# A change to a kernel

A Trainium2 kernel in raw Bass. Each change is traced through the code before it is run; then its result is given, and at the end why.

## The inputs

The reference program's inputs, by name, type and shape:

~~~text
x: float32 [4, 512, 128]
cond_1024: float32 [4, 128]
ctx_1024: float32 [4, 77, 128]
L0_xcond_attn1_wq: float32 [128, 1024]
L0_xcond_attn1_wk: float32 [128, 1024]
L0_xcond_attn1_wv: float32 [128, 1024]
L0_xcond_attn1_wo: float32 [1024, 128]
L0_xcond_attn1_bo: float32 [128]
L0_xcond_attn2_wq: float32 [128, 1024]
L0_xcond_attn2_wk: float32 [128, 1024]
L0_xcond_attn2_wv: float32 [128, 1024]
L0_xcond_attn2_wo: float32 [1024, 128]
L0_xcond_attn2_bo: float32 [128]
L0_xcond_ff_w1: float32 [128, 1024]
L0_xcond_ff_b1: float32 [1024]
L0_xcond_ff_w2: float32 [512, 128]
L0_xcond_ff_b2: float32 [128]
L0_xcond_norm1_w: float32 [128, 256]
L0_xcond_norm1_b: float32 [256]
L0_xcond_norm2_w: float32 [128, 256]
L0_xcond_norm2_b: float32 [256]
L0_xcond_norm3_w: float32 [128, 256]
L0_xcond_norm3_b: float32 [256]
L0_ffn_ln_g: float32 [128]
L0_ffn_ln_b: float32 [128]
L0_ffn_Wq: float32 [128, 1024]
L0_ffn_Wk: float32 [128, 1024]
L0_ffn_Wv: float32 [128, 1024]
L0_ffn_q_scale: float32 [16, 1, 64]
L0_ffn_k_scale: float32 [16, 1, 64]
L0_ffn_Wo: float32 [1024, 128]
L0_ffn_gate_w: float32 [128, 8]
L0_ffn_gate_b: float32 [8]
L0_ffn_w1: float32 [8, 128, 512]
L0_ffn_b1: float32 [8, 512]
L0_ffn_w2: float32 [8, 512, 128]
L0_ffn_b2: float32 [8, 128]
L1_xcond_W: float32 [128, 128]
L1_xcond_kernel: float32 [256, 384]
L1_xcond_recurrent_kernel: float32 [128, 384]
L1_xcond_bias: float32 [384]
L1_ffn_gate_w: float32 [8, 128]
L1_ffn_w1: float32 [8, 128, 512]
L1_ffn_w2: float32 [8, 512, 128]
~~~

## The kernel

This version passes the check below. Parts that the changes do not touch are left out, as marked.

~~~python
import math
from contextlib import ExitStack
import concourse.bass as bass
from concourse import mybir
F32 = mybir.dt.float32
BF16 = mybir.dt.bfloat16
U32 = mybir.dt.uint32
ALU = mybir.AluOpType
ACT = mybir.ActivationFunctionType
AX = mybir.AxisListType
P = 128
B = 4
S = 512
NT = S // P
CTX = 77
CPAD = 96
NP = 8
HD = 64
E = 8
FC = 4
# ... lines 21 to 28 left out
LATE = {"masks": 2 * P, "ones_half": P, "cond_t": B, "norm_w": 6 * P, "norm_b": 6, "ctx_t": B * CPAD, "ctx_k": 3 * P,
        "bo1_rows": P, "bo2_rows": P, "ffb2_rows": P, "ln_cols": 2, "g_rows": P, "b_rows": P, "qk_gain": 2 * NP,
# ... lines 31 to 35 left out
def layer_norm(nc, ln, name, src, eps_sb, ident, rows_out=None, cols_out=None, scale=None, shift=None,
               add_to=None, gain_rows=None, bias_rows=None, per=NT):
    n_tiles = B * per
    with ExitStack() as ctx:
# ... lines 40 to 42 left out
        std, rstd = sb("std", [P, n_tiles]), sb("rstd", [P, n_tiles])
        xn = rows_out if gain_rows is None and rows_out is not None else sb("xn", [P, n_tiles, P])
# ... lines 45 to 49 left out
        def _(dve):
# ... lines 51 to 56 left out
            last.then_inc(ln["aggr"].sem, 1)
            wait(dve, "sqrt", 1)
            dve.reciprocal(rstd[:], std[:]).then_inc(ln["rstd"].sem, 1)
            wait(dve, "rstd", 1)
            for b in range(B):
                for i in range(b * per, (b + 1) * per):
                    last = dve.tensor_scalar(xn[:, i, :], src[:, i // per * NT + i % per, :], mv[:, i, 0:1], rstd[:, i:i + 1], ALU.subtract,
                                             ALU.mult)
                last.then_inc(ln["xn"].sem, 1)
            if gain_rows is not None:
                wait(dve, "xn", B)
                dve.tensor_tensor(xn[:], xn[:], gain_rows, ALU.mult).then_inc(ln["gained"].sem, 1)
                wait(dve, "gained", 1)
                dve.tensor_tensor(xn[:], xn[:], bias_rows, ALU.add).then_inc(ln["biased"].sem, 1)
                wait(dve, "biased", 1)
                dve.tensor_tensor(rows_out[:], xn[:], add_to[:], ALU.add)
        @block.scalar
        def _(act):
            wait(act, "aggr", 1)
            act.activation(std[:], mv[:, :, 1], ACT.Sqrt, bias=eps_sb).then_inc(ln["sqrt"].sem, 1)
            if cols_out is not None:
                for b in range(B):
                    wait(act, "turned", b + 1)
                    act.activation(cols_out(b), tp[b][:, 0:per * P], ACT.Identity, bias=shift(b), scale=scale(b))
        if cols_out is not None:
            @block.tensor
            def _(pe):
                for b in range(B):
                    wait(pe, "xn", b + 1)
                    for j in range(per):
                        last = pe.transpose(tp[b][:, j * P:(j + 1) * P], xn[:, b * per + j, :], ident)
                    last.then_inc(ln["turned"].sem, 1)
    for what, n in (("stats", 1), ("aggr", 1), ("sqrt", 1), ("rstd", 1), ("xn", B), ("turned", B * (cols_out is not None)),
                    ("gained", gain_rows is not None), ("biased", gain_rows is not None)):
# ... lines 91 to 97 left out
def turns(eng, turn):
    for pair in range(NP):
        turn(pair)
def attention(nc, spent, name, h_cols, y, wqkv, wo, ident, out_bias=None, masks=None, norm=None, q_scale=1.0, on_pool=None):
    causal = masks is not None
    U = 2 * NT
# ... lines 104 to 111 left out
    with ExitStack() as ctx:
# ... lines 113 to 142 left out
        def _(sp):
            def turn(pair):
# ... lines 145 to 148 left out
            turns(sp, turn)
        @block.tensor
        def _(pe):
# ... lines 152 to 213 left out
            def turn(pair):
                for b in range(B):
                    it = pair * B + b
                    first = isinstance(pair, int) and it == 0
# ... lines 218 to 220 left out
                    if first:
# ... lines 222 to 224 left out
                    if norm is not None:
                        project_v(it, b)
                        if not first:
# ... lines 228 to 230 left out
                    if norm is None:
                        project_v(it, b)
                        if not first:
# ... lines 234 to 248 left out
            turns(pe, turn)
            project_out(NP * B - 1, NP - 1)
        @block.scalar
        def _(act):
# ... lines 253 to 283 left out
            def turn(pair):
# ... lines 285 to 317 left out
            turns(act, turn)
        @block.vector
        def _(dve):
# ... lines 321 to 340 left out
            def turn(pair):
                for b in range(B):
                    it = pair * B + b
                    first = isinstance(pair, int) and it == 0
# ... lines 345 to 351 left out
                    if not first:
# ... lines 353 to 376 left out
            turns(dve, turn)
            add_out(NP * B - 1, B - 1)
def first_causal(nc, spent, name, h_cols, y, wqkv, wo, ident, masks, norm, q_scale, kc, vc):
    U = 2 * B
# ... lines 381 to 667 left out
def context_attention(nc, spent, name, h_cols, y, keys, outs, s_outs, ident, out_bias):
# ... lines 669 to 672 left out
    with ExitStack() as ctx:
# ... lines 674 to 683 left out
        s_sc, s_top, s_shift, s_exp, s_total, s_rt, s_pn, s_pt, s_pte, s_po, s_y, s_y0, s_pad = (
            sem(n) for n in ("sc", "top", "shift", "exp", "total", "rt", "pn", "pt", "pte", "po", "y", "y0", "pad"))
# ... lines 686 to 695 left out
        def _(pe):
            def scores(i):
                for half in range(2):
                    u = 2 * i + half
                    wait_positive(pe, s_shift, u - 1)
# ... lines 701 to 732 left out
        def _(act):
            act.preload_act_table_set("natural_log_exp_and_others")
            for i in range(NTT + 2):
                if i < NTT:
                    for u in (2 * i, 2 * i + 1):
                        act.wait_ge(s_shift, u + 1)
# ... lines 739 to 756 left out
        def _(dve):
# ... lines 758 to 760 left out
            def shift(u):
# ... lines 762 to 764 left out
                dve.tensor_tensor(banks(shifted[:, u % 2, :]), scored(u), by_head, ALU.subtract).then_inc(s_shift, 1)
# ... lines 766 to 778 left out
            for u in range(2 * NTT + 2):
# ... lines 780 to 783 left out
                if u < 2 * NTT:
                    shift(u)
# ... lines 786 to 856 left out
def first_experts(nc, spent, name, h_cols, acc, gates, w1, b1, w2):
    RING = 3
    with ExitStack() as ctx:
# ... lines 860 to 868 left out
        s_up, s_gelu, s_down, s_acc = sem("up"), sem("gelu"), sem("down"), sem("acc")
# ... lines 870 to 879 left out
        def _(pe):
# ... lines 881 to 886 left out
            def second_product(e):
                wait_positive(pe, s_acc, e - 1)
# ... lines 889 to 908 left out
        def _(dve):
            for e in range(E):
                dve.wait_ge(s_down, e + 1)
                wait_positive(dve, s_acc, e)
# ... lines 913 to 916 left out
                last.then_inc(s_acc, 1)
def best_experts(nc, name, h_cols, h_rows, acc, gw, ident, numbers, scratch, w1, w2):
    NTT, UNITS, RING = B * NT, E * B, 8
    with ExitStack() as ctx:
# ... lines 921 to 936 left out
        first, turned, up, down = pb("first"), pb("turned"), pb("up"), pb("down")
        sums = [pb(f"sums{b}") for b in range(B)]
        s_w, s_fetch = [sem(f"w{k}") for k in range(2)], [sem(f"fetch{k}") for k in range(RING)]
        (s_copy, s_fill, s_numbers, s_lg, s_step, s_exp, s_tiles, s_tp, s_best, s_places, s_float, s_lists, s_slots, s_turn, s_tokens, s_up, s_gelu,
         s_down, s_result, s_spread, s_sums) = (
            sem(n) for n in ("copy", "fill", "numbers", "lg", "step", "exp", "tiles", "tp", "best", "places", "float", "lists", "slots", "turn", "tokens",
# ... lines 943 to 953 left out
        def _(pool):
            pool.wait_ge(s_copy, 16)
            pool.wait_ge(s_slots, B)
            for i, e, b in units:
                wait_positive(pool, s_turn, i - RING + 1)
# ... lines 959 to 962 left out
        def _(pe):
# ... lines 964 to 966 left out
            def turn_tokens(i, e, b):
                pe.wait_ge(s_fetch[i % RING], 16 * (i // RING + 1))
                wait_positive(pe, s_tokens, i - 1)
                pe.transpose(turned[:, i % 2 * P:i % 2 * P + P], fetched[:, i % RING, :], ident).then_inc(s_turn, 1)
# ... lines 971 to 991 left out
            for i in range(NTT):
                last = pe.matmul(first[:, i * E:(i + 1) * E], h_cols[:, i * P:(i + 1) * P], gw, start=True, stop=True)
# ... lines 994 to 1025 left out
        def _(dve):
            def spread_of(x):
                return x[:].rearrange("p (t a) -> p t a", a=1).broadcast_to([P, NTT, E])
            def take_tokens(i, e, b):
                dve.wait_ge(s_turn, i + 1)
# ... lines 1031 to 1045 left out
            dve.tensor_copy(logits[:], first[:, 0:NTT * E].rearrange("p (t e) -> p t e", e=E)).then_inc(s_step, 1)
# ... lines 1047 to 1174 left out
def recurrence(nc, x_t, score_w, gate_w, h_w, x_w, mask_l, mask_r, spread, h0_t, later):
    with ExitStack() as ctx:
# ... lines 1177 to 1184 left out
        def late_sem(n):
            return ctx.enter_context(nc.semaphore(f"bg_{n}"))
# ... lines 1187 to 1193 left out
        fill = sb("fill", 2 * P, BF16)
        ps_sg, ps_own, ps_tz = pb("ps_sg"), pb("ps_own"), pb("ps_tz")
        ps_s, ps_g, ps_t, ps_z = ps_sg[:, 0:P], ps_sg[:, P:2 * P], ps_tz[:, 0:P], ps_tz[:, P:2 * P]
        (s_init, s_load, s_table, s_score, s_ownmm, s_total, s_rcmm, s_zmm, s_max, s_exp, s_pt, s_rt, s_own, s_prer, s_thr, s_prez,
         s_thz, s_u, s_cin, s_cand, s_tz, s_onez, s_tc, s_h, s_olds, s_hist) = (
            sem(n) for n in ("init", "load", "table", "score", "ownmm", "total", "rcmm", "zmm", "max", "exp", "pt", "rt", "own",
                             "prer", "thr", "prez", "thz", "u", "cin", "cand", "tz", "onez", "tc", "h", "olds", "hist"))
        h_cols, x, y, g_rows, b_rows, gain, bias, ident = (later[n] for n in (
            "h_cols", "x", "y", "g_rows", "b_rows", "gain", "bias", "ident"))
        w1, b1, w2, wqkv, wo, kc, vc, masks, qk_gain, gw, gb_rows, b2 = (later[n] for n in (
            "w1", "b1", "w2", "wqkv", "wo", "kc", "vc", "masks", "qk_gain", "gate_w", "gate_b_rows", "b2"))
        bk_in, bk_pair, bk_turn, bk_out = pb("bg_in"), [pb("bg_pair0"), pb("bg_pair1")], pb("bg_turn"), pb("bg_out")
        RING = 3
        w1_sb, w2_sb, b1_sb = tile("w1", RING, FC * P), tile("w2", RING, FC, P), tile("b1", E, FC)
        u, sq, hid = tile("u", 3, S), tile("sq", 2, S), tile("hid", 2, S)
        half_gates = tile("half_gates", B * NT * E)
        s_w = [late_sem(f"w{i}") for i in range(RING)]
        s_b1, s_up, s_bu, s_bsq, s_poly, s_arg, s_bth, s_hid, s_down, s_acc = (
            late_sem(n) for n in ("b1", "up", "u", "sq", "poly", "arg", "th", "hid", "down", "acc"))
        xn = tile("xn", B, P)
        stats, mv, var, rstd, nshift, power = (tile(n, *k) for n, k in (
            ("stats", (B, 6)), ("mv", (B, 2)), ("var", (B,)), ("rstd", (B,)), ("shift", (B,)), ("power", (B,))))
# ... lines 1216 to 1223 stand in the diff
        qk_sq, ss, rn, rows = tile("qk_sq", 4, HD), tile("ss", 4), tile("rn", 4), tile("rows", 2 * P)
        q_sb, k_own, v_own = tile("q", P), tile("k_own", P), tile("v_own", 3, P)
        probs, o_sb = tile("probs", 2, S), tile("o", P)
        amax, asum, arsum, q_gain10, inverse = tile("amax", 2), tile("asum", 2), tile("arsum", 2), tile("q_gain10", NP), tile("inverse", 1)
        s_wa = [late_sem(f"wa{i}") for i in range(2)]
        (s_pj, s_asq, s_ss, s_av, s_rn, s_rows, s_qkt, s_aq, s_asc, s_amax, s_aexp, s_art, s_apn, s_apt, s_apte, s_val, s_oe, s_awo, s_add) = (
            late_sem(n) for n in ("pj", "asq", "ss", "av", "rn", "rows", "qkt", "aq", "asc", "amax", "aexp", "art", "apn", "apt", "apte",
                                  "val", "oe", "awo", "add"))
        block = ctx.enter_context(nc.Block())
        n_init = 16
        history = x_t
        C, U = E * FC, NP * B
        PACE = {1: 2, 2: 2, 3: 3}
# ... lines 1237 to 1251 stand in the diff
            return states[:, at + 2:at + 3 * B:3]
        def own_tiles(of, g):
            return of[:].rearrange("p (b t) d -> p b t d", t=NT)[:, :, g, :]
        def source(norm):
            return own_tiles(x if norm[1] == "i" else y, norm[0])
        def turned_probs(g, m):
            return u[:, 0:2, :] if PACE[g] == 2 and m % 2 else hid[:]
        def qk_bank(g):
            return bk_out if PACE[g] == 2 else bk_turn
        def chunks_at(t, first):
            for g, at in EXPERTS.items():
                if 0 <= t - at - first < C:
                    yield g, t - at - first, (g - 1) * C + t - at - first
        def units_at(t, stage):
            for g, at in ATTENTION.items():
                n, rest = divmod(t - at - STAGES[PACE[g]][stage], PACE[g])
                if rest == 0 and 0 <= n < U:
                    yield g, n, (g - 1) * U + n
        def norms_at(t, first):
            for at, norm in enumerate(NORMS):
                if t == FIRST[norm] + first:
                    yield at, norm
        def gating_at(t, first):
            for at, g in enumerate(GATING):
                if t == GATING[g] + first:
                    yield at, g
        def experts_at(t, first):
            for g, at in EXPERTS.items():
                e, rest = divmod(t - at - first, FC)
                if rest == 0 and 0 <= e < E:
                    yield g, e, (g - 1) * E + e
# ... lines 1283 to 1301 left out
        def _(pe):
# ... lines 1303 to 1312 left out
            def up(g, n, m):
                e, f = m // FC, n % FC
                wait_positive(pe, s_bu, m)
                if n == 0:
                    pe.wait_ge(s_rows, g * U)
                    pe.wait_ge(s_av, g * U)
                    pe.wait_ge(s_cols, g)
# ... lines 1320 to 1322 left out
            def down(g, n, m, half):
                e, f = m // FC, n % FC
                pe.wait_ge(s_hid, m + 1)
                if f == 0:
                    wait_positive(pe, s_acc, (e - 1) * B)
# ... lines 1328 to 1334 left out
            def project(g, n, m):
# ... lines 1336 to 1339 left out
                wait_positive(pe, s_bu, (g - 1) * C)
# ... lines 1341 to 1343 left out
            def turn_qk(g, n, m):
                pe.wait_ge(s_rows, m + 1)
                if PACE[g] == 2:
                    wait_positive(pe, s_add, m - 3)
                else:
                    wait_positive(pe, s_apte, 2 * (m - 2) + 2)
                    wait_positive(pe, s_xt, turned)
                wait_positive(pe, s_hid, (g - 1) * C)
# ... lines 1352 to 1354 left out
            def scores(g, n, m):
# ... lines 1356 to 1359 left out
                wait_positive(pe, s_acc, (g - 1) * E * B)
# ... lines 1361 to 1370 left out
            def turn_probs(g, n, m, j):
# ... lines 1372 to 1374 left out
                wait_positive(pe, s_xt, turned)
                if PACE[g] == 3 and j == 0:
# ... lines 1377 to 1381 left out
            def values(g, n, m):
# ... lines 1383 to 1386 left out
                if PACE[g] == 2:
# ... lines 1388 to 1395 left out
            def project_out(g, n, m):
                pe.wait_ge(s_oe, m + 1)
                pe.matmul(bk_out[:, P:2 * P], o_sb[:], wo_sb[:, m // B % 2, :], start=True, stop=True).then_inc(s_awo, 1)
            def turn_rows(at, norm):
                nonlocal turned
                pe.wait_ge(s_norm, B * at + B)
                pe.wait_ge(s_apte, taken)
                pe.wait_ge(s_aq, (taken + 1) // 2)
                if norm[1] == "i":
                    pe.wait_ge(s_hid, norm[0] * C)
                    turned += 1
                for j in range(B):
                    last = pe.transpose(bk_turn[:, j * P:(j + 1) * P], xn[:, j, :], ident)
                last.then_inc(s_turn, 1)
            def gate_logits(at, g):
                pe.wait_ge(s_cols, g)
                pe.wait_ge(s_aexp, 2 * g * U)
                for j in range(B):
                    last = pe.matmul(bk_pair[1][:, j * E:(j + 1) * E], tokens[:, j, g * P:(g + 1) * P], gw, start=True, stop=True)
                last.then_inc(s_lg, 1)
            def turn_gates(at, g):
                pe.wait_ge(s_gate, at + 1)
# ... lines 1418 to 1426 stand in the diff
                busy = False
                for g, n, m in chunks_at(t, 4):
                    down(g, n, m, 1)
                    busy = True
                for g, n, m in units_at(t, "turn"):
                    turn_qk(g, n, m)
                    busy = True
                for j in range(2):
# ... lines 1435 to 1440 stand in the diff
            def before_scores(t):
                busy = False
                for g, n, m in chunks_at(t, 0):
                    up(g, n, m)
                    busy = True
                for g, n, m in chunks_at(t, 3):
                    down(g, n, m, 0)
                    busy = True
                for g, n, m in units_at(t, "project"):
                    project(g, n, m)
                    busy = True
                for g, n, m in units_at(t, "out"):
                    project_out(g, n, m)
                    busy = True
                for g, n, m in units_at(t, "scores"):
                    scores(g, n, m)
                    busy = True
                for g, n, m in units_at(t, "values"):
                    values(g, n, m)
                    busy = True
                for at, norm in norms_at(t, 4):
                    if norm[1] != "h":
                        turn_rows(at, norm)
                        busy = True
                for at, g in gating_at(t, 5):
# ... lines 1466 to 1475 stand in the diff
            for t in range(S):
                if t:
                    pe.wait_ge(s_own, t)
                wait_positive(pe, s_xt, t // P)
                for c in range(4):
                    pe.matmul(ps_own[32 * c:32 * c + B, 0:96], x_t[:, B * t:B * (t + 1)], x_w[:, c, :], start=True, stop=False,
                              tile_position=(0, 32 * c), skip_group_check=True)
                busy = t and before_scores(t - 1)
                wait_positive(pe, s_u, t)
                pe.matmul(ps_s[:, 0:CTX + 1], mask_l, mask_r[:, 0:CTX + 1], start=True, stop=False, skip_group_check=True)
                if not busy:
                    wait_positive(pe, s_prez, t)
                    for i in range(6):
                        fill_in(2 * P, ps_tz)
                pe.wait_ge(s_h, t + 1)
                for b in range(B):
                    last = pe.matmul(ps_s[32 * b:32 * b + B, 0:CTX + 1], state(t), score_w[:, b, 0:CTX + 1], start=False, stop=True,
                                     tile_position=(0, 32 * b), skip_group_check=True)
                last.then_inc(s_score, 1)
                for c in range(4):
                    last = pe.matmul(ps_own[32 * c:32 * c + B, 0:P], state(t), h_w[:, c, :], start=False, stop=True,
                                     tile_position=(0, 32 * c), skip_group_check=True)
# ... lines 1498 to 1510 left out
        def _(act):
# ... lines 1512 to 1522 left out
                act.wait_ge(s_arg, m + 1)
                wait_positive(act, s_hid, m - 1)
                if n < 2:
                    act.wait_ge(s_add, g * U)
                act.activation((bk_turn, bk_out)[m % 2][:], sq[:, m % 2, :], ACT.Tanh).then_inc(s_bth, 1)
            def normalise(at, norm, j):
                act.wait_ge(s_rstd, 4 * at + 4)
                act.activation(xn[:, j, :], source(norm)[:, j, :], ACT.Identity, bias=nshift[:, j:j + 1],
                               scale=rstd[:, j:j + 1]).then_inc(s_norm, 1)
            def take_rows(at, norm):
                g, which = norm
                act.wait_ge(s_turn, 1 + sum(w != "h" for _, w in NORMS[:at]))
                if which == "g":
                    act.activation(tokens[:, :, g * P:(g + 1) * P], bk_turn[:].rearrange("p (b t) -> p b t", t=P), ACT.Identity,
                                   bias=bias, scale=gain).then_inc(s_cols, 1)
                else:
                    act.activation(x_t[:].rearrange("p (t b) -> p b t", b=B)[:, :, g * P:(g + 1) * P],
                                   bk_turn[:].rearrange("p (b t) -> p b t", t=P), ACT.Copy).then_inc(s_xt, 1)
            def gate_exponentials(at, g):
                act.wait_ge(s_gstep, 6 * at + 3)
                act.activation(expd[:], shifted[:], ACT.Exp).then_inc(s_gexp, 1)
            def take_gates(at, g):
# ... lines 1545 to 1551 stand in the diff
                wait_positive(act, s_ss, m)
                act.activation(qk_sq[:], bk_in[:, 0:2 * P].rearrange("p (h d) -> p h d", d=HD), ACT.Square).then_inc(s_asq, 1)
            def take_v(g, n, m):
                pair, b = divmod(n, B)
                if g == 3:
                    wait_positive(act, s_val, m - 2)
                act.activation(v_own[:, m % 3, :] if g == 3 else vc[:, pair, b, g, :], bk_in[:, 2 * P:3 * P], ACT.Copy).then_inc(s_av, 1)
            def take_qk(g, n, m):
                pair, b = divmod(n, B)
                act.wait_ge(s_qkt, m + 1)
                wait_positive(act, s_asc, 2 * m)
                act.activation(k_own[:] if g == 3 else kc[:, pair, b, g * P:(g + 1) * P], qk_bank(g)[:, P:2 * P], ACT.Copy,
                               scale=qk_gain[:, NP + pair:NP + pair + 1])
                act.activation(q_sb[:], qk_bank(g)[:, 0:P], ACT.Copy, scale=q_gain10[:, pair:pair + 1]).then_inc(s_aq, 1)
            def exponentials(g, n, m, j):
                act.wait_ge(s_amax, 2 * m + j + 1)
                wait_positive(act, s_apt, 2 * (m - 1) + j + 1)
                act.activation(probs[:, j, 0:(g + 1) * P], bk_pair[j][:, 0:(g + 1) * P], ACT.Exp, bias=amax[:, j:j + 1],
                               accum_out=asum[:, j:j + 1]).then_inc(s_aexp, 1)
            def take_turned(g, n, m, j):
                act.wait_ge(s_apt, 2 * m + j + 1)
                wait_positive(act, s_val, m - 1 if PACE[g] == 2 else m)
                if n < 2:
                    wait_positive(act, s_down, 2 * (g - 1) * C)
                act.activation(turned_probs(g, m)[:, j, 0:(g + 1) * P], bk_turn[:, 0:(g + 1) * P], ACT.Copy).then_inc(s_apte, 1)
            def take_out(g, n, m):
                act.wait_ge(s_val, m + 1)
                wait_positive(act, s_awo, m)
                act.activation(o_sb[:], bk_out[:, 0:P], ACT.Copy).then_inc(s_oe, 1)
            def after_exp(t):
                for g, n, m in chunks_at(t, 1):
                    square(g, n, m)
                for g, n, m in units_at(t, "squares"):
                    square_qk(g, n, m)
                for g, n, m in units_at(t, "turn"):
                    take_qk(g, n, m)
                for g, n, m in units_at(t, "out"):
                    take_out(g, n, m)
                for g, n, m in units_at(t, "probs0"):
                    take_turned(g, n, m, 0)
                for g, n, m in units_at(t, "exp1"):
                    if PACE[g] == 2:
                        exponentials(g, n, m, 1)
                for g, n, m in units_at(t, "probs1"):
                    if PACE[g] == 3:
                        take_turned(g, n, m, 1)
                for at, norm in norms_at(t, 3):
                    normalise(at, norm, 0)
# ... lines 1600 to 1605 stand in the diff
                for g, n, m in chunks_at(t, 0):
                    unit_input(g, n, m)
                for g, n, m in units_at(t, "squares"):
                    take_v(g, n, m)
                for g, n, m in units_at(t, "probs1"):
                    if PACE[g] == 2:
                        take_turned(g, n, m, 1)
                for g, n, m in units_at(t, "exp0"):
                    exponentials(g, n, m, 0)
                for g, n, m in units_at(t, "exp1"):
                    if PACE[g] == 3:
                        exponentials(g, n, m, 1)
                for at, norm in norms_at(t, 3):
                    normalise(at, norm, 2)
                    normalise(at, norm, 3)
# ... lines 1621 to 1628 stand in the diff
            act.wait_ge(s_b1, 16)
            act.activation(cand[:], th_r[:, 0:32], ACT.Exp).then_inc(s_table, 1)
            act.wait_ge(s_table, 1)
            for t in range(S):
                act.wait_ge(s_max, t + 1)
                act.activation(p[:, 0:CTX + 1], ps_s[:, 0:CTX + 1], ACT.Exp, bias=negmax[:, 0:1], accum_out=total[:, 0:1])\
                   .then_inc(s_exp, 1)
                after_exp(t)
                act.wait_ge(s_prer, t + 1)
                act.activation(th_r[:, 1:64:2], pre_r[:], ACT.Tanh, scale=0.5).then_inc(s_thr, 1)
                act.wait_ge(s_prez, t + 1)
                act.activation(th_z[:], pre_z[:], ACT.Tanh, scale=0.5).then_inc(s_thz, 1)
                act.wait_ge(s_cin, t + 1)
                act.activation(cand[:], c_in[:, 1:64:2], ACT.Tanh).then_inc(s_cand, 1)
                act.wait_ge(s_tz, t + 1)
                act.activation(factors[:, 2:3 * B:3], th_z_t[:, 0:B], ACT.Copy, bias=0.5, scale=-0.5).then_inc(s_onez, 1)
                after_candidate(t)
        @block.gpsimd
        def _(pool):
            def argument(g, n, m):
                pool.wait_ge(s_bsq, m + 1)
                pool.tensor_scalar(sq[:, m % 2, :], sq[:, m % 2, :], GELU_CUBE, GELU_LINEAR, ALU.mult, ALU.add).then_inc(s_poly, 1)
                pool.wait_ge(s_poly, m + 1)
                pool.tensor_tensor(sq[:, m % 2, :], sq[:, m % 2, :], u[:, m % 3, :], ALU.mult).then_inc(s_arg, 1)
            def norm_scales(at, norm):
                pool.wait_ge(s_aggr, B * at + B)
                wait_positive(pool, s_norm, B * at)
                pool.tensor_scalar(var[:], mv[:, :, 1], EPS, None, ALU.add).then_inc(s_rstd, 1)
                pool.wait_ge(s_rstd, 4 * at + 1)
                pool.tensor_tensor(rstd[:], var[:], power[:], ALU.pow).then_inc(s_rstd, 1)
                pool.wait_ge(s_rstd, 4 * at + 2)
# ... lines 1660 to 1673 stand in the diff
                wait_positive(pool, s_rows, m)
                pool.tensor_scalar(ss[:], ss[:], EPS_L2, None, ALU.add).then_inc(s_rn, 1)
                pool.wait_ge(s_rn, 2 * m + 1)
                pool.tensor_tensor(rn[:], ss[:], power[:], ALU.pow).then_inc(s_rn, 1)
            def scale_probs(g, n, m, j):
                pool.wait_ge(s_aexp, 2 * m + j + 1)
                pool.tensor_tensor(arsum[:, j:j + 1], asum[:, j:j + 1], inverse[:, 0:1], ALU.pow).then_inc(s_art, 1)
                pool.wait_ge(s_art, 2 * m + j + 1)
# ... lines 1682 to 1687 stand in the diff
                    for g, n, m in units_at(t, f"scale{j}"):
                        scale_probs(g, n, m, j)
                for g, n, m in units_at(t, "scales"):
# ... lines 1691 to 1703 stand in the diff
                pool.tensor_tensor(terms[:, 0:3 * B].rearrange("p (b k) -> p b k", k=3)[:, :, 1:3],
                                   state(t).rearrange("p (b a) -> p b a", a=1).broadcast_to([P, B, 2]),
                                   signs[:].rearrange("p (b k) -> p b k", k=2), ALU.mult).then_inc(s_olds, 1)
                if t:
                    pool.tensor_copy(history[:, (t - 1) * B:t * B], state(t)).then_inc(s_hist, 1)
                after_history(t)
            pool.wait_ge(s_h, S + 1)
            pool.tensor_copy(history[:, (S - 1) * B:S * B], state(S)).then_inc(s_hist, 1)
        @block.vector
        def _(dve):
            def hidden(g, n, m):
                dve.wait_ge(s_bth, m + 1)
                wait_positive(dve, s_down, 2 * (m - 1))
                dve.scalar_tensor_tensor(out=hid[:, m % 2, :], in0=(bk_turn, bk_out)[m % 2][:], scalar=1.0, in1=u[:, m % 3, :],
                                         op0=ALU.add, op1=ALU.mult).then_inc(s_hid, 1)
            def add_expert(g, e, m, j):
                dve.wait_ge(s_down, 2 * FC * (m + 1))
                if e:
                    dve.wait_ge(s_acc, (m - 1) * B + j + 1)
                else:
                    dve.wait_ge(s_y, g)
                    dve.wait_ge(s_gstep, 6 * g)
                at = j * NT + g
                dve.scalar_tensor_tensor(out=y[:, at, :], in0=bk_pair[m % 2][:, j * P:(j + 1) * P],
                                         scalar=half_gates[:, at * E + e:at * E + e + 1], in1=y[:, at, :],
                                         op0=ALU.mult, op1=ALU.add).then_inc(s_acc, 1)
            def statistics(at, norm, j):
                g, which = norm
                if which == "g":
                    dve.wait_ge(s_add, g * U)
                elif which == "h":
                    dve.wait_ge(s_acc, g * E * B)
                else:
                    dve.wait_ge(s_x, g)
                dve.bn_stats(stats[:, j, :], source(norm)[:, j, :]).then_inc(s_stat, 1)
            def moments(at, norm, j):
                dve.wait_ge(s_stat, B * at + j + 1)
                wait_positive(dve, s_rstd, 4 * at)
                dve.bn_aggr(mv[:, j, :], stats[:, j, :]).then_inc(s_aggr, 1)
            def spread_rows(of):
                return of[:].rearrange("p (t a) -> p t a", a=1).broadcast_to([P, B, E])
            def gate_bias(at, g):
                dve.wait_ge(s_lg, at + 1)
                dve.tensor_tensor(logits[:], bk_pair[1][:, 0:B * E].rearrange("p (t e) -> p t e", e=E),
                                  gb_rows.rearrange("p (a e) -> p a e", a=1).broadcast_to([P, B, E]), ALU.add).then_inc(s_gstep, 1)
            def gate_maximum(at, g):
                dve.wait_ge(s_gstep, 6 * at + 1)
                dve.tensor_reduce(top[:], logits[:], axis=AX.X, op=ALU.max).then_inc(s_gstep, 1)
            def gate_shift(at, g):
                dve.wait_ge(s_gstep, 6 * at + 2)
                dve.tensor_tensor(shifted[:], logits[:], spread_rows(top), ALU.subtract).then_inc(s_gstep, 1)
            def gate_sums(at, g):
                dve.wait_ge(s_gexp, at + 1)
                dve.tensor_reduce(gsum[:], expd[:], axis=AX.X, op=ALU.add).then_inc(s_gstep, 1)
            def gate_reciprocals(at, g):
                dve.wait_ge(s_gstep, 6 * at + 4)
                dve.reciprocal(rgsum[:], gsum[:]).then_inc(s_gstep, 1)
            def gate_product(at, g):
                dve.wait_ge(s_gstep, 6 * at + 5)
                dve.tensor_tensor(gate[:], expd[:], spread_rows(rgsum), ALU.mult).then_inc(s_gate, 1)
            def gate_halves(at, g):
# ... lines 1765 to 1769 left out
                wait_positive(dve, s_rn, 2 * m)
                dve.tensor_reduce(ss[:], qk_sq[:], axis=AX.X, op=ALU.add).then_inc(s_ss, 1)
            def scale_rows(g, n, m):
                dve.wait_ge(s_rn, 2 * m + 2)
                dve.wait_ge(s_av, m + 1)
                wait_positive(dve, s_qkt, m)
                dve.tensor_tensor(rows[:].rearrange("p (h d) -> p h d", d=HD), bk_in[:, 0:2 * P].rearrange("p (h d) -> p h d", d=HD),
                                  rn[:].rearrange("p (h a) -> p h a", a=1).broadcast_to([P, 4, HD]), ALU.mult).then_inc(s_rows, 1)
            def maximum(g, n, m, j):
                dve.wait_ge(s_asc, 2 * m + j + 1)
                wait_positive(dve, s_aexp, 2 * (m - 1) + j + 1)
                dve.tensor_reduce(amax[:, j:j + 1], bk_pair[j][:, 0:(g + 1) * P], axis=AX.X, op=ALU.max, negate=True).then_inc(s_amax, 1)
            def add_out(g, n, m):
                pair, b = divmod(n, B)
                dve.wait_ge(s_awo, m + 1)
                at = b * NT + g
                if pair == 0:
                    dve.tensor_copy(y[:, at, :], bk_out[:, P:2 * P]).then_inc(s_add, 1)
                else:
                    dve.wait_ge(s_add, m - B + 1)
                    dve.tensor_tensor(y[:, at, :], y[:, at, :], bk_out[:, P:2 * P], ALU.add).then_inc(s_add, 1)
# ... lines 1791 to 1797 stand in the diff
                    add_out(g, n, m)
                for g, n, m in units_at(t, "max0"):
                    if PACE[g] == 3:
                        maximum(g, n, m, 0)
                for g, n, m in units_at(t, "max1"):
                    if PACE[g] == 2:
                        maximum(g, n, m, 1)
                for at, norm in norms_at(t, 0):
                    statistics(at, norm, 0)
                    statistics(at, norm, 1)
# ... lines 1808 to 1819 stand in the diff
                    if PACE[g] == 2:
                        maximum(g, n, m, 0)
                for g, n, m in units_at(t, "max1"):
                    if PACE[g] == 3:
                        maximum(g, n, m, 1)
                for at, norm in norms_at(t, 0):
                    statistics(at, norm, 2)
                    statistics(at, norm, 3)
# ... lines 1828 to 1834 stand in the diff
            dve.memset(power[:], -0.5).then_inc(s_init, 1)
            dve.memset(inverse[:], -1.0).then_inc(s_init, 1)
            dve.tensor_scalar(q_gain10[:], qk_gain[:, 0:NP], QK_SCALE, None, ALU.mult).then_inc(s_init, 1)
            dve.memset(total[:], 1.0).then_inc(s_init, 1)
            dve.memset(th_r[:], 0.0).then_inc(s_init, 1)
            dve.memset(terms[:], 0.0).then_inc(s_init, 1)
            dve.memset(factors[:, 0:3 * B:3], 0.0)
            dve.memset(factors[:, 1:3 * B:3], 1.0).then_inc(s_init, 1)
            dve.memset(signs[:, 0:2 * B:2], -1.0)
            dve.memset(signs[:, 1:2 * B:2], 1.0).then_inc(s_init, 1)
            dve.memset(fill[:], 1.0).then_inc(s_init, 1)
            dve.memset(ps_own[:], 0.0).then_inc(s_init, 1)
            dve.memset(ps_sg[:], 0.0).then_inc(s_init, 1)
            dve.memset(ps_z, 0.0)
            dve.memset(ps_t, 1.0).then_inc(s_init, 1)
            dve.memset(own[:], 0.0).then_inc(s_init, 1)
            halved = h_w[:, :, 32:64]
            dve.tensor_scalar(h_w[:, :, 96:P], h_w[:, :, 96:P], 0.5, None, ALU.mult).then_inc(s_init, 1)
            dve.tensor_scalar(halved, halved, 0.5, None, ALU.mult).then_inc(s_init, 1)
            dve.wait_ge(s_init, n_init)
            dve.wait_ge(s_load, 16)
            dve.tensor_copy(state(0), h0[:]).then_inc(s_h, 1)
# ... lines 1857 to 1926 left out
def program(nc, a, out):
    with ExitStack() as ctx:
        def sb(n, shape, dt=F32):
            return ctx.enter_context(nc.sbuf_tensor(n, shape, dt))
        ln = {n: Counted(ctx.enter_context(nc.semaphore(f"ln_{n}")))
              for n in ("stats", "aggr", "sqrt", "rstd", "xn", "turned", "gained", "biased")}
# ... lines 1933 to 1974 left out
        b_rows = c["b_rows"].rearrange("p (a d) -> p a d", a=1).broadcast_to([P, B * NT, P])
# ... lines 1976 to 1980 left out
        gain, bias = (lambda b: c["ln_cols"][:, 0:1]), (lambda b: c["ln_cols"][:, 1:2])
# ... lines 1982 to 1993 left out
        scale, shift = columns_of(0)
        layer_norm(nc, ln, "ln_b", y, eps, ident, cols_out=by_batch, scale=scale, shift=shift)
# ... lines 1996 to 2004 left out
        scale, shift = columns_of(1)
        layer_norm(nc, ln, "ln_c", y, eps, ident, cols_out=by_batch, scale=scale, shift=shift)
        context_attention(nc, spent, "cross", h_cols, y, cross_keys, cross_outs, s_outs, ident, c["bo2_rows"])
        cross.close()
        scale, shift = columns_of(2)
        layer_norm(nc, ln, "ln_d", y, eps, ident, cols_out=by_batch, scale=scale, shift=shift)
# ... lines 2011 to 2015 left out
        layer_norm(nc, ln, "ln_f", y, eps, ident, cols_out=by_batch, scale=gain, shift=bias)
        with ExitStack() as own:
# ... lines 2018 to 2022 left out
            layer_norm(nc, ln, "ln_g", y, eps, ident, scale=gain, shift=bias, per=HEAD, cols_out=lambda b: h_cols[:, b * S:b * S + HEAD * P])
# ... lines 2024 to 2027 left out
            layer_norm(nc, ln, "ln_h", y, eps, ident, rows_out=first_tiles(x), add_to=first_tiles(x), gain_rows=g_rows[:, 0:B, :],
                       bias_rows=b_rows[:, 0:B, :], per=1)
# ... lines 2030 to 2033 left out
            layer_norm(nc, ln, "ln_i", x, eps, ident, scale=one, shift=zero, per=1,
# ... lines 2035 to 2039 left out
            later = {"h_cols": h_cols[:], "x": x, "y": y, "g_rows": g_rows[:, 0:B, :],
                     "b_rows": b_rows[:, 0:B, :], "gain": c["ln_cols"][:, 0:1], "bias": c["ln_cols"][:, 1:2], "ident": ident,
# ... lines 2042 to 2046 left out
        layer_norm(nc, ln, "ln_j", x, eps, ident, rows_out=y, cols_out=by_batch, scale=one, shift=zero)
# ... lines 2048 to 2053 left out
def laid_out(np, i):
# ... lines 2055 to 2078 left out
    a["b_rows"] = np.broadcast_to(f["L0_ffn_ln_b"], (P, P))
# ... lines 2080 to 2124 left out
~~~

## The check

Each version is built for the chip and then run in the instruction-level simulator with its race detector on. The run must end, and the outputs must be finite and agree with the reference within bounds. A version can fail by a data race, a semaphore race, a deadlock, NaN or inf, wrong values, a read of memory that it has not written, or a refusal by the build. The simulator fills memory that was never written with NaN and refuses most reads of bytes that still belong to an earlier tile.

## Change 1, to the kernel above

~~~diff
--- before.py
+++ after.py
@@ -1216,8 +1216,8 @@
         logits, shifted, expd, gate = (tile(n, B, E) for n in ("logits", "shifted", "expd", "gate"))
         top, gsum, rgsum = (tile(n, B) for n in ("top", "gsum", "rgsum"))
         gates_t = ctx.enter_context(nc.sbuf_tensor("bg_gates_t", [E, B * P], F32))
-        s_stat, s_aggr, s_rstd, s_norm, s_gain, s_x, s_turn, s_cols, s_xt = (
-            late_sem(n) for n in ("stat", "aggr", "rstd", "norm", "gain", "x", "turn", "cols", "xt"))
+        s_stat, s_aggr, s_rstd, s_norm, s_gain, s_shift, s_x, s_turn, s_cols, s_xt = (
+            late_sem(n) for n in ("stat", "aggr", "rstd", "norm", "gain", "shift", "x", "turn", "cols", "xt"))
         s_lg, s_gstep, s_gexp, s_gate, s_gt, s_gte, s_b2, s_y = (
             late_sem(n) for n in ("lg", "gstep", "gexp", "gate", "gt", "gte", "b2", "y"))
         wa_sb, wo_sb = tile("wa", 2, 3, P), tile("wo", 2, P)
@@ -1237,15 +1237,15 @@
         ATTENTION, GATING, EXPERTS = {1: 0}, {}, {}
         for g in (1, 2, 3):
             if g > 1:
-                ATTENTION[g] = EXPERTS[g - 1] + C + (5 if PACE[g] == 2 else 2)
+                ATTENTION[g] = EXPERTS[g - 1] + C + (3 if PACE[g] == 2 else 1)
             GATING[g] = ATTENTION[g] + PACE[g] * (U - 1) + 10
-            EXPERTS[g] = GATING[g] + 5
+            EXPERTS[g] = GATING[g] + 7
         STAGES = {2: {"project": 0, "squares": 1, "scales": 1, "rows": 2, "turn": 2, "scores": 3, "max0": 4, "exp0": 4, "max1": 5, "exp1": 5,
                       "scale0": 5, "scale1": 6, "probs0": 6, "probs1": 7, "values": 8, "out": 9, "add": 10},
                   3: {"project": 0, "squares": 1, "scales": 2, "rows": 3, "turn": 3, "scores": 4, "max0": 5, "exp0": 5, "max1": 6, "exp1": 6,
                       "scale0": 6, "scale1": 7, "probs0": 7, "probs1": 8, "values": 8, "out": 9, "add": 10}}
         NORMS = [(g, n) for g in (1, 2, 3) for n in "ghi"]
-        FIRST = {n: {"g": GATING[n[0]], "h": EXPERTS[n[0]] + C + 7, "i": EXPERTS[n[0]] + C + 13}[n[1]] for n in NORMS}
+        FIRST = {n: {"g": GATING[n[0]], "h": EXPERTS[n[0]] + C + 5, "i": EXPERTS[n[0]] + C + 11}[n[1]] for n in NORMS}
         tokens = h_cols.rearrange("p (b s) -> p b s", s=S)
         def state(t):
             at = t % 2 * 3 * B
@@ -1418,9 +1418,9 @@
                 for j in range(B):
                     last = pe.transpose(bk_pair[1][0:E, j * P:(j + 1) * P], gate[:, j, :], ident)
                 last.then_inc(s_gt, 1)
-            def gate_biases(at, g):
+            def gate_biases(at, g, pair):
                 pe.wait_ge(s_gte, at + 1)
-                for j in range(B):
+                for j in (2 * pair, 2 * pair + 1):
                     last = pe.matmul(bk_pair[1][:, j * P:(j + 1) * P], gates_t[:, j * P:(j + 1) * P], b2, start=True, stop=True)
                 last.then_inc(s_b2, 1)
             def after_own(t):
@@ -1435,6 +1435,12 @@
                     for g, n, m in units_at(t, f"probs{j}"):
                         turn_probs(g, n, m, j)
                         busy = True
+                for at, g in gating_at(t, 9):
+                    turn_gates(at, g)
+                    busy = True
+                for at, g in gating_at(t, 10):
+                    gate_biases(at, g, 1)
+                    busy = True
                 if not busy:
                     wait_positive(pe, s_prez, t)
                     fill_in(2 * P, ps_tz)
@@ -1466,10 +1472,7 @@
                     gate_logits(at, g)
                     busy = True
                 for at, g in gating_at(t, 9):
-                    turn_gates(at, g)
-                    busy = True
-                for at, g in gating_at(t, 10):
-                    gate_biases(at, g)
+                    gate_biases(at, g, 0)
                     busy = True
                 return busy
             pe.wait_ge(s_init, n_init)
@@ -1545,7 +1548,7 @@
                 act.wait_ge(s_gt, at + 1)
                 act.activation(gates_t[:], bk_pair[1][0:E, :], ACT.Copy).then_inc(s_gte, 1)
             def take_biases(at, g):
-                act.wait_ge(s_b2, at + 1)
+                act.wait_ge(s_b2, 2 * at + 2)
                 act.activation(own_tiles(y, g), bk_pair[1][:].rearrange("p (b d) -> p b d", d=P), ACT.Copy).then_inc(s_y, 1)
             def square_qk(g, n, m):
                 act.wait_ge(s_pj, m + 1)
@@ -1600,6 +1603,8 @@
                     normalise(at, norm, 1)
                 for at, g in gating_at(t, 7):
                     gate_exponentials(at, g)
+                for at, g in gating_at(t, 9):
+                    take_gates(at, g)
             def after_candidate(t):
                 for g, n, m in chunks_at(t, 2):
                     tangent(g, n, m)
@@ -1621,8 +1626,6 @@
                 for at, norm in norms_at(t, 4):
                     if norm[1] != "h":
                         take_rows(at, norm)
-                for at, g in gating_at(t, 9):
-                    take_gates(at, g)
                 for at, g in gating_at(t, 10):
                     take_biases(at, g)
             act.wait_ge(s_init, n_init)
@@ -1660,14 +1663,14 @@
                 pool.tensor_tensor(nshift[:], mv[:, :, 0], rstd[:], ALU.mult).then_inc(s_rstd, 1)
                 pool.wait_ge(s_rstd, 4 * at + 3)
                 pool.tensor_scalar(nshift[:], nshift[:], -1.0, None, ALU.mult).then_inc(s_rstd, 1)
+            def shift_rows(at, g):
+                pool.tensor_tensor(own_tiles(x, g), own_tiles(x, g), b_rows, ALU.add).then_inc(s_shift, 1)
             def gain_rows(at, norm):
                 pool.wait_ge(s_norm, B * at + B)
                 pool.tensor_tensor(xn[:], xn[:], g_rows, ALU.mult).then_inc(s_gain, 1)
-            def shift_rows(at, norm):
-                pool.wait_ge(s_gain, 2 * norm[0] - 1)
-                pool.tensor_tensor(xn[:], xn[:], b_rows, ALU.add).then_inc(s_gain, 1)
             def add_rows(at, norm):
-                pool.wait_ge(s_gain, 2 * norm[0])
+                pool.wait_ge(s_gain, norm[0])
+                pool.wait_ge(s_shift, norm[0])
                 pool.tensor_tensor(own_tiles(x, norm[0]), own_tiles(x, norm[0]), xn[:], ALU.add).then_inc(s_x, 1)
             def qk_norms(g, n, m):
                 pool.wait_ge(s_ss, m + 1)
@@ -1682,6 +1685,14 @@
                 row = probs[:, j, 0:(g + 1) * P]
                 pool.tensor_scalar(row, row, arsum[:, j:j + 1], None, ALU.mult).then_inc(s_apn, 1)
             def after_history(t):
+                for at, norm in norms_at(t, 4):
+                    if norm[1] == "h":
+                        gain_rows(at, norm)
+                for at, norm in norms_at(t, 5):
+                    if norm[1] == "h":
+                        add_rows(at, norm)
+                for at, g in gating_at(t, 5):
+                    shift_rows(at, g)
                 for g, n, m in chunks_at(t, 2):
                     argument(g, n, m)
                 for j in range(2):
@@ -1691,13 +1702,6 @@
                     qk_norms(g, n, m)
                 for at, norm in norms_at(t, 2):
                     norm_scales(at, norm)
-                for at, norm in norms_at(t, 4):
-                    if norm[1] == "h":
-                        gain_rows(at, norm)
-                        shift_rows(at, norm)
-                for at, norm in norms_at(t, 5):
-                    if norm[1] == "h":
-                        add_rows(at, norm)
             pool.wait_ge(s_init, n_init)
             for t in range(S):
                 pool.wait_ge(s_h, t + 1)
@@ -1791,7 +1795,12 @@
             def before_maximum(t):
                 for j in range(B):
                     for g, e, m in experts_at(t, 8 + j):
-                        add_expert(g, e, m, j)
+                        if e < E - 1:
+                            add_expert(g, e, m, j)
+                for j in range(2):
+                    for g, e, m in experts_at(t, 8 + j):
+                        if e == E - 1:
+                            add_expert(g, e, m, 2 * j)
                 for g, n, m in units_at(t, "rows"):
                     scale_rows(g, n, m)
                 for g, n, m in units_at(t, "add"):
@@ -1808,12 +1817,16 @@
                 for at, norm in norms_at(t, 1):
                     moments(at, norm, 0)
                     moments(at, norm, 1)
-                for first, do in ((6, gate_bias), (7, gate_shift), (8, gate_sums), (9, gate_product)):
+                for first, do in ((6, gate_bias), (7, gate_shift), (8, gate_reciprocals), (9, gate_halves)):
                     for at, g in gating_at(t, first):
                         do(at, g)
             def before_gates(t):
                 for g, n, m in chunks_at(t, 3):
                     hidden(g, n, m)
+                for j in range(2):
+                    for g, e, m in experts_at(t, 8 + j):
+                        if e == E - 1:
+                            add_expert(g, e, m, 2 * j + 1)
                 for g, n, m in units_at(t, "squares"):
                     sum_squares(g, n, m)
                 for g, n, m in units_at(t, "max0"):
@@ -1828,7 +1841,7 @@
                 for at, norm in norms_at(t, 1):
                     moments(at, norm, 2)
                     moments(at, norm, 3)
-                for first, do in ((6, gate_maximum), (8, gate_reciprocals), (9, gate_halves)):
+                for first, do in ((6, gate_maximum), (7, gate_sums), (8, gate_product)):
                     for at, g in gating_at(t, first):
                         do(at, g)
             dve.memset(p[:], 0.0).then_inc(s_init, 1)
~~~

### Trace

1. The diff, hunk by hunk.
- Semaphores: adds `s_shift`.
- Schedule: changes `ATTENTION`, `EXPERTS` and `FIRST`.
- PE: `gate_biases` is split in two pairs on `bk_pair[1]`. `turn_gates` and pair 1 move to `after_own`, and pair 0 stays in `before_scores`.
- ACT: `take_biases` waits for `2 * at + 2`, and `take_gates` moves to `after_exp`.
- Pool: `shift_rows` now adds `b_rows` to `own_tiles(x, g)` at gating step 5 and increments `s_shift`. `gain_rows` makes one increment, and `add_rows` waits on both semaphores. The norm work moves to the front of `after_history`.
- DVE: the last expert's `add_expert` calls are spread over `before_maximum` (j = 0, 2) and `before_gates` (j = 1, 3). The gate steps are packed closer.

2. Schedule numbers, with C = 8·4 = 32 and U = 8·4 = 32.
- Before: GATING[1] = 0 + 2·31 + 10 = 72, EXPERTS[1] = 77, ATTENTION[2] = 114, GATING[2] = 186, EXPERTS[2] = 191, ATTENTION[3] = 225, GATING[3] = 328, EXPERTS[3] = 333. FIRST h = 116, 230, 372 and i = 122, 236, 378.
- After: 72, EXPERTS[1] = 79, ATTENTION[2] = 79 + 32 + 3 = 114, GATING[2] = 186, EXPERTS[2] = 193, ATTENTION[3] = 226, GATING[3] = 329, EXPERTS[3] = 336. FIRST h = 116, 230, 373 and i = 122, 236, 379.
The round-3 dates move later by one, except EXPERTS[3], which moves by three.

3. Gate chain, round 1 (at = 0). DVE runs `gate_bias` at t = 78 in `before_maximum` (gstep 1) and `gate_maximum` in `before_gates(78)` (2). At 79 `gate_shift` gives 3, ACT `gate_exponentials` runs in `after_exp(79)`, and `gate_sums` in `before_gates(79)` waits for `s_gexp` 1 and gives 4. At 80 `gate_reciprocals` gives 5 and `gate_product` gives `s_gate` 1. `gate_halves` comes at 81, with its body left out. The order of the counts agrees with each wait.

4. Do the bank accesses of the gates stay ordered? `turn_gates` in `after_own(81)` waits for `s_gate` 1. `take_gates` waits for `s_gt` 1. Both `gate_biases` halves wait for `s_gte` 1 before they overwrite `bk_pair[1]`. The two halves make `s_b2` 2 per round, and ACT waits for `2 * at + 2`, that is 2, 4, 6. The PE order is pair 0 in `before_scores(81)`, then pair 1 under `gating_at(t, 10)`, so the reader starts after both. The first expert in `bk_pair[1]` is e = 1, whose `down` comes at 79 + 4 + 3 = 86 and needs `s_hid`. That rests on an ACT `tangent` issued after `take_biases`, and ACT is strict FIFO. No conflict there.

5. The new `shift_rows` write. `own_tiles(x, 1)` is changed on Pool at t = 77. The printed readers of that x tile are `add_rows`, which waits for `s_shift` ≥ 1, and norm i, whose `statistics` wait for `s_x`. Norms g and h read y. `xn` is read by `add_rows` only after `s_gain` ≥ norm[0], with one increment per round. The operands are SBUF and the same [P, B, P] shape that `xn` had, and Pool may use SBUF. The sum x + b + g·n is the same up to rounding.

6. The last expert on DVE, round 1. `experts_at(t, first)` yields e = 7 when t − 79 − first = 28.
- `before_maximum`: `8 + 0` gives t = 115, `add_expert(..., 0)`; `8 + 1` gives t = 116, `add_expert(..., 2)`.
- `before_gates`: t = 115, j = 1; t = 116, j = 3.
Expert 6 ends at 79 + 24 + 11 = 114, so up to there `s_acc` reaches 28. After 115 it is 30, and after `before_maximum(116)`'s add it is 31. The 32nd increment sits in `before_gates(116)`.

7. Who needs 32? `FIRST[(1, "h")]` = 79 + 32 + 5 = 116. In `before_maximum(116)`, after the adds, `norms_at(t, 0)` calls `statistics(at, norm, 0)`. For which == "h" this emits `dve.wait_ge(s_acc, g * E * B)` = 32. Only 31 increments precede it on the queue. The printed `s_acc` increments all come from `add_expert` on this same DVE queue.

8. Could `before_gates(116)` be issued ahead of `before_maximum(116)`? The calls are in left-out lines. The gate chain settles it: the passing code puts `gate_bias` (first 6) in `before_maximum` and `gate_maximum` (first 6) in `before_gates`, and the latter waits for `s_gstep` `6 * at + 1`, which only the former's increment supplies. With the opposite order the passing version would stop at t = 78. So `before_maximum(t)` precedes `before_gates(t)`, and the VectorE queue is strict FIFO. The wait for 32 stands in front of the instruction that makes it 32.

9. Contrast with the old dates: e = 7 was added at 77 + 28 + 8 + j = 113 to 116, all in `before_maximum` and ahead of the statistics. The split of j = 3 into `before_gates` removed that margin. Rounds 2 and 3 show the same pattern: 193 + 28 + 9 = 230 against FIRST 230, and 336 + 28 + 9 = 373 against 373.

10. Remaining place: the x_t deadline. Norm i of round 3 has FIRST 379, so `turn_rows` falls in `before_scores(383)`, which PE calls in loop t = 384. That loop first executes `wait_positive(pe, s_xt, t // P)` with 384 // 128 = 3. The third `s_xt` increment comes from `take_rows`, which waits for `s_turn` from that very `turn_rows`. Before, it was 382, issued in loop 383. This is a second cycle, on PE, which would be met later.

11. Does anything fail before t = 116? `add_expert` for e = 7, j = 1 waits for (m − 1)·B + 2 = 26, already met by 28. PE's `down` waits use lower counts. The hunks for PE, ACT and Pool close as in steps 3 to 5, and nothing earlier appears.

12. Weighing: the DVE self-wait at t = 116 (`s_acc` at 31, wait for 32) is certain on every schedule. The PE cycle at t = 384 is equally certain but later. The recurrence needs DVE at every step, so all engines stop. The forecast is a deadlock.

Verdict before the run: it deadlocks (chance of passing: 2 in 100).

### Result

The version deadlocked.

~~~text
DeadlockException: Deadlock detected!
simulate(): machine quiescent with 52 timeline(s) still parked — deadlock:
  core 0 I-11336: parked on SemWait { wait: SyncWait { sync_type: semaphore, id: 179, ant_name: Some("bg_pj"), wait_mode: sem_ge_imm, wait_value: Some(36), wait_reg: None }, receive_overhead_ns: 0 }
  core 0 I-18608: parked on SemWait { wait: SyncWait { sync_type: semaphore, id: 121, ant_name: Some("gru_exp"), wait_mode: sem_ge_imm, wait_value: Some(117), wait_reg: None }, receive_overhead_ns: 29 }
[cut]
~~~

## Trying a fix

Step 7 found it: `gru_exp` parked at 117 is the exponential of t = 116, behind VectorE's wait for 32; `bg_pj` 36 belongs to later work; the message is cut. A repair needs per-tile `s_acc` counts, and for step 10 round 3's norm i at 378.

~~~diff
--- before.py
+++ after.py
@@ -1246,5 +1246,5 @@
                       "scale0": 6, "scale1": 7, "probs0": 7, "probs1": 8, "values": 8, "out": 9, "add": 10}}
         NORMS = [(g, n) for g in (1, 2, 3) for n in "ghi"]
-        FIRST = {n: {"g": GATING[n[0]], "h": EXPERTS[n[0]] + C + 5, "i": EXPERTS[n[0]] + C + 11}[n[1]] for n in NORMS}
+        FIRST = {n: {"g": GATING[n[0]], "h": EXPERTS[n[0]] + C + 5, "i": EXPERTS[n[0]] + C + (10 if n[0] == 3 else 11)}[n[1]] for n in NORMS}
         tokens = h_cols.rearrange("p (b s) -> p b s", s=S)
         def state(t):
@@ -1737,5 +1737,5 @@
                     dve.wait_ge(s_add, g * U)
                 elif which == "h":
-                    dve.wait_ge(s_acc, g * E * B)
+                    dve.wait_ge(s_acc, (g * E - 1) * B + j + 1)
                 else:
                     dve.wait_ge(s_x, g)
~~~

At 116 the statistics now wait for 29 and 30, then for 31 and 32 after the last add in `before_gates`; each count precedes its reader. Norm i of round 3 starts at 378, the same step as `add_rows`, which needs only `s_h` 379 and earlier Pool work. `turn_rows` then falls in PE loop 383, before the wait at 384. The remaining risk is a left-out wait or a race in the repacked gate steps, hidden by the first stop. Chance of passing: 81 in 100.

The patched version passed the check.

The parked wait on `gru_exp` is one for the count 117 that the exponential of t = 116 makes; it is not that exponential itself. The printed lines of the message do not name `bg_acc`, and the call that puts `before_maximum(116)` ahead of that step's maximum is in left-out lines. Per-tile counts are not the only repair: with the add for j = 3 back in `before_maximum`, ahead of the statistics, the wait for 32 would be met too, but part of the split would be lost. The run confirms that the patched version ends and agrees with the reference; it was not run on a chip. The patch cures the fault and keeps the split adds and the repacked gate chain. It gives up one step of slack: in round 3 `add_rows` and norm i's first statistics now share t = 378. The dates hunk was not tested alone, so the run does not prove that it was needed.

## Why change 1 failed

VectorE's queue is strict FIFO, as the Trainium skill's page "PSUM — Partial Sum Buffer" states, so a wait cannot be met by an increment that stands behind it on the same queue. Before the change, all four adds of the last expert were in `before_maximum` and ahead of the statistics; the change put the add for j = 3 into `before_gates`, behind the statistics' wait for 32 in the same step. The patched wait still covers the add to the tile that `bn_stats` reads, so the data order is kept.

A chip would hang too (not run).

The trace in hindsight. The forecast of a deadlock was right. Steps 6 to 8 decided it and hold, with the order of the two functions drawn from `gate_bias` and `gate_maximum`, because the calls themselves are left out. Two steps are inexact, without effect on the forecast. Step 1 says that Pool's norm work moves to the front, but only `gain_rows`, `add_rows` and `shift_rows` move and `norm_scales` stays. Step 5's list leaves out a printed reader of `x`, the later `ln_j`, which takes the finished sum.

Step 10's second cycle follows from the printed code, but the failing run stopped long before t = 384 and could not show it. The patched version moves that date and passes, which agrees with step 10 without testing it alone.

To carry over. When a change moves increments of a count, or a wait for it, on one engine's queue, leave out of each wait's count the increments that stand behind it on that queue, and check above all the step where consumer and producer dates meet. When schedule dates move, check also the steps at which another loop needs the result, here t = 384.
